# A change to a kernel

A Trainium2 kernel in raw Bass. Each change is traced through the code before it is run; then its result is given, and at the end why.

## The inputs

From the reference program:

~~~python
kernel_name = 'mk_flamingo_gated_d1_seqx_r8_21f7b5'
~~~

The reference program's inputs, by name, type and shape:

~~~text
x: float32 [64, 64, 256]
ctx_2048: float32 [64, 64, 256]
g_xattn: float32 [1]
g_ffn: float32 [1]
L0_xattn_Wq: float32 [256, 256]
L0_xattn_Wk: float32 [256, 256]
L0_xattn_Wv: float32 [256, 256]
L0_ffn_w_gate: float32 [1024, 256]
L0_ffn_w_up: float32 [1024, 256]
L0_ffn_w_down: float32 [256, 1024]
~~~

## The kernel

This version passes the check below. Parts that the changes do not touch are left out, as marked.

~~~python
import concourse.bass as bass
from concourse import mybir
from contextlib import ExitStack
F32 = mybir.dt.float32
F32R = mybir.dt.float32r
F16 = mybir.dt.float16
BF16 = mybir.dt.bfloat16
I32 = mybir.dt.int32
ALU = mybir.AluOpType
ACT = mybir.ActivationFunctionType
AX = mybir.AxisListType
BATCH, SEQ, DIM = 64, 64, 256
HEADS, HD = 32, 8
HIDDEN = 1024
P = 128
PAIRS = BATCH * SEQ // P
GROUP = 4
GROUPS = PAIRS // GROUP
KD = DIM // P
CH = HIDDEN // P
RND = 4
TPR = HEADS // 2 // RND
GRP_T = 8
# ... lines 24 to 29 stand in the diff
    [("D", 0, 0), ("D", 0, 1), ("D", 1, 0), ("D", 1, 1), ("D", 2, 0), ("D", 2, 1)],
    [("D", 3, 0), ("D", 3, 1), ("G", 0), ("U", 0), ("G", 1), ("U", 1)],
# ... lines 32 to 59 stand in the diff
            back = 2 if piece[0] == "D" else 1
            ok = self.looped or 0 <= self.grp - back < GROUPS
            out.append(piece if ok else None)
        return out
# ... lines 64 to 75 stand in the diff
    if not isinstance(value, int) or value > 0:
        eng.wait_ge(sem, value)
def flamingo_block(nc, x, ctx_in, g_attn, g_ffn, w_qkv, w_up, w_down, out):
    x_t = x.rearrange("(i t b) s d -> i t (b s) d", b=P // SEQ, t=2 * GROUP)
    c_t = ctx_in.rearrange("(i t b) s d -> i t (b s) d", b=P // SEQ, t=2 * GROUP)
    out_g = out.rearrange("(i g t b) s d -> i g (b s) t d", b=P // SEQ, t=GROUP, g=2)
    wqkv_d = w_qkv.rearrange("(k p) n -> p k n", p=P)
# ... lines 83 to 85 left out
    with stack:
        def sb(name, shape, dt=F32):
            return stack.enter_context(nc.sbuf_tensor(name, shape, dt))
        def sem(name):
            return stack.enter_context(nc.semaphore(name))
        wqkv_hi, wqkv_lo = (sb(f"wqkv_{n}", [P, KD, 3 * DIM], F32R) for n in ("hi", "lo"))
        wup_hi, wup_lo = (sb(f"wup_{n}", [P, KD, 2 * HIDDEN], F32R) for n in ("hi", "lo"))
        wdn_hi, wdn_lo = (sb(f"wdn_{n}", [P, CH, DIM], F32R) for n in ("hi", "lo"))
# ... lines 94 to 97 left out
        one_and_half = sb("one_and_half", [P, 1])
        eps = sb("eps", [P, 1])
        gates = sb("gates", [P, 2])
        tgates = sb("tgates", [P, 2])
        ffn_gate = sb("ffn_gate", [P, 1])
        xbuf = sb("xbuf", [P, 4, DIM])
        cbuf = sb("cbuf", [P, 4, DIM])
        st1, mv1, ve1, rstd1 = sb("st1", [P, 6]), sb("mv1", [P, 2]), sb("ve1", [P, 1]), sb("rstd1", [P, 1])
        st2, mv2, ve2, rstd2 = sb("st2", [P, 6]), sb("mv2", [P, 2]), sb("ve2", [P, 1]), sb("rstd2", [P, 1])
        spare = sb("spare", [P, 2])
        xn = sb("xn", [P, 2, DIM])
        tT_hi, tT_lo = (sb(f"tT_{n}", [P, 2 * KD, P], F32R) for n in ("hi", "lo"))
        sq = sb("sq", [P, 2 * DIM])
        ss, half_ms, rqk, nt = (sb(n, [P, 2 * HEADS]) for n in ("ss", "half_ms", "rqk", "nt"))
        qk32 = sb("qk32", [P, 2 * DIM])
        q4 = sb("q4", [P, HEADS, 4, HD], F16)
        k4 = sb("k4", [P, HEADS, 4, HD], F16)
        qT = sb("qT", [P, GRP_T, 2, SEQ], F16)
        kT = sb("kT", [P, GRP_T, 2, 2, SEQ], F16)
        parity = sb("parity", [P, 2])
        vrem = sb("vrem", [P, DIM])
        vn = sb("vn", [P, HEADS, 3, HD], BF16)
        vp_flat = sb("vp", [P, 4 * HEADS * VW], BF16)
        vp = vp_flat[:, :].rearrange("p (u t b a c) -> p u t b a c", u=2, b=2, a=2, c=VW)
        p32 = sb("p32", [P, RND, 512])
        p_hi = sb("p_hi", [P, RND, 512], F16)
        p_lo = sb("p_lo", [P, RND, 512], F16)
        oa = sb("oa", [P, HEADS, VW])
        asum = sb("asum", [P, DIM])
        rinv = sb("rinv", [P, HEADS])
# ... lines 128 to 147 stand in the diff
        S = {n: sem(n) for n in names}
        x_in = [S[f"x_in{i}"] for i in range(4)]
        c_in = [S[f"c_in{i}"] for i in range(4)]
        w_in = [S[f"w_in{i}"] for i in range(2)]
        pieces = [(wqkv_d[:, k, :], wqkv_hi[:, k, :], wqkv_lo[:, k, :]) for k in range(KD)]
        for k in range(KD):
            for u in range(2):
                c = slice(u * HIDDEN, (u + 1) * HIDDEN)
                pieces.append((wup_d[:, k, c], wup_hi[:, k, c], wup_lo[:, k, c]))
        for u in range(2):
            c = slice(4 * u, 4 * u + 4)
            flat = "p k n -> p (k n)"
            pieces.append((wdn_d[:, c, :], wdn_hi[:, c, :].rearrange(flat), wdn_lo[:, c, :].rearrange(flat)))
        QKV_PIECES, UP_PIECES = KD, 3 * KD
# ... lines 162 to 170 stand in the diff
            def load_weights(i):
                if i >= 2:
                    sp.wait_ge(S["w_lo"], i - 1)
                dst = staged(i)
                if i >= UP_PIECES:
                    dst = dst.rearrange("p (k n) -> p k n", n=DIM)
# ... lines 177 to 200 stand in the diff
            def product(o, left, right, first, last):
                (lh, ll), (rh, rl) = left, right
                mm(o, lh, rh, start=first, stop=False)
                mm(o, lh, rl, start=False, stop=False)
# ... lines 205 to 223 stand in the diff
                                       (wqkv_hi[:, k, col:col + DIM], wqkv_lo[:, k, col:col + DIM]),
# ... lines 225 to 236 stand in the diff
                    for g in range(GRP_T):
                        last = nc.tensor.transpose(ps[:, g * P:(g + 1) * P], rows[:, g, :], ident16[:, :])
# ... lines 239 to 248 stand in the diff
                    g = TPR * (r // 2) + tt
# ... lines 250 to 274 stand in the diff
                if piece is None:
                    return
                if piece[0] == "D":
                    _, j, part = piece
                    if (j, part) == (0, 0):
                        pe.wait_ge(S["h_hi_done"], s.group_count(CH, 1))
# ... lines 281 to 289 stand in the diff
                                       c == 0, c == CH - 1)
                    if part:
# ... lines 292 to 347 stand in the diff
            def split_weights(i):
# ... lines 349 to 392 stand in the diff
                    to = oa[rows, :, :].rearrange("p (g u a) c -> p g u (a c)", u=2, a=2)
                    g = TPR * (r // 2)
                    last = nc.scalar.activation(to[:, g:g + TPR, r % 2, :], o[:, :, b, :], ACT.Copy)
                last.then_inc(S["o_done"], 1)
            def ffn_event(s, i):
                piece = s.pieces()[i]
                if piece is None or piece[0] == "D":
                    return
# ... lines 401 to 412 stand in the diff
            for i in range(QKV_PIECES):
                split_weights(i)
# ... lines 415 to 456 stand in the diff
            slots(act, emit)
            act.wait_ge(S["out_stored"], 16 * GROUPS)
        @block.vector
        def _(dve):
            v = nc.vector
            v.memset(parity[:, :], 0.0).then_inc(S["parity_made"], 1)
            dve.wait_ge(S["parity_made"], 1)
            for j in range(4):
                last = v.memset(parity[32 * j:32 * j + 32, j % 2:j % 2 + 1], 1.0)
            last.then_inc(S["parity_made"], 1)
            v.memset(one_and_half[:, :], 1.5)
# ... lines 468 to 470 left out
            for a in range(2):
                last = v.memset(vp[SEQ * a:SEQ * (a + 1), :, :, :, a, 3 * HD:VW], 1.0)
            last.then_inc(S["zeroed"], 1)
            def split_weights(i):
                dve.wait_ge(S["w_hi"], i + 1)
                v.tensor_tensor(pieces[i][2], staged(i), pieces[i][1].bitcast(F32), ALU.subtract).then_inc(S["w_lo"], 1)
# ... lines 477 to 564 stand in the diff
                    return
                if piece[0] == "D":
                    _, j, part = piece
# ... lines 568 to 626 stand in the diff
        @block.gpsimd
        def _(pool):
            g = nc.gpsimd
            g.memset(eps[:, :], LN_EPS)
            g.memset(ident32[:, :], 0.0).then_inc(S["const_made"], 1)
            g.memset(ident16[:, :], 0.0).then_inc(S["const_made"], 1)
            pool.wait_ge(S["const_made"], 3)
# ... lines 634 to 661 stand in the diff
                piece = s.pieces()[i]
                if piece is None or piece[0] != "U":
# ... lines 664 to 680 stand in the diff
           L0_ffn_w_gate, L0_ffn_w_up, L0_ffn_w_down):
    import numpy as np
    import concourse.bacc as bacc
    from concourse.bass_utils import run_bass_kernel_spmd
    kv = np.concatenate([np.asarray(L0_xattn_Wk), np.asarray(L0_xattn_Wv)], axis=0)
    w_qkv = np.concatenate([np.asarray(L0_xattn_Wq), kv[0::2], kv[1::2]], axis=0).T
# ... lines 687 to 693 left out
    for name, a in arrays.items():
        a = arrays[name] = np.ascontiguousarray(a)
        args.append(nc.dram_tensor(name, a.shape, mybir.dt.from_np(a.dtype), kind="ExternalInput").ap())
    args.append(nc.dram_tensor("out", (BATCH, SEQ, DIM), F32, kind="ExternalOutput").ap())
# ... lines 698 to 700 left out
~~~

## The check

Each version is built for the chip and then run in the instruction-level simulator with its race detector on. The run must end, and the outputs must be finite and agree with the reference within bounds. A version can fail by a data race, a semaphore race, a deadlock, NaN or inf, wrong values, a read of memory that it has not written, or a refusal by the build. The simulator fills memory that was never written with NaN and refuses most reads of bytes that still belong to an earlier tile. The race detector takes semaphore waits and drains, with what follows from them, as order. Queue order serves between TensorE's matmuls and transposes, except in the row-tile case below; on another engine it does not order a compute instruction's write after an earlier compute instruction's read, whatever the distance. It also counts as data races, when nothing orders them, two engines on one PSUM bank and 32-partition quadrant, reads included; two matmuls from different row tiles of one tiling mode into one bank and quadrant; and two Pool instructions in which different Q7 cores both read or both write the same 16 partitions, the cores being counted from each operand's start partition. A wait on an engine's compute instruction covers its earlier compute instructions. Most reads of SBUF or PSUM bytes last written under another tensor's name are refused, padding included.

## Change 1, to the kernel above

~~~diff
--- before.py
+++ after.py
@@ -24,6 +24,8 @@
 VW = 3 * HD + 1
 LN_EPS, RMS_EPS = 1e-5, 1e-6
 RSQRT_BITS = float(0x5F3759DF - (1 << 22))
+POOL_ROUNDS = (1, 3)
+DVE_ROUNDS = tuple(r for r in range(RND) if r not in POOL_ROUNDS)
 NEWTON = 3
 SCALE = float(HD) ** -0.5
 FFN_PIECES = [
@@ -32,28 +34,24 @@
     [("G", 2), ("U", 2), ("G", 3), ("U", 3), ("G", 4), ("U", 4)],
     [("G", 5), ("U", 5), ("G", 6), ("U", 6), ("G", 7), ("U", 7)],
 ]
-class Slot:
-    def __init__(self, turn, half, q):
-        self.turn, self.half, self.q = turn, half, q
+class Step:
+    def __init__(self, turn, half, q, looped):
+        self.turn, self.half, self.q, self.looped = turn, half, q, looped
         self.grp = turn * 2 + half
-        self.looped = not isinstance(turn, int)
-    def count(self, per_pair, back, extra=0):
-        return self.grp * (GROUP * per_pair) + (per_pair * (self.q - back) + extra)
+    def back(self, n):
+        place = GROUP * self.half + self.q - n
+        turns, place = divmod(place, 2 * GROUP)
+        return Step(self.turn + turns if turns else self.turn, place // GROUP, place % GROUP, self.looped)
+    def exists(self):
+        return self.looped or 0 <= GROUP * self.grp + self.q < PAIRS
+    def done(self, back=0, per=1):
+        return self.grp * (GROUP * per) + per * (self.q - back + 1)
+    def part(self, n, per=RND):
+        return self.grp * (GROUP * per) + (per * self.q + n)
     def group_count(self, per_group, back, extra=0):
         return self.grp * per_group + (extra - per_group * back)
-    def has_pair(self, back):
-        return self.looped or 0 <= GROUP * self.grp + self.q - back < PAIRS
-    def buf(self, back, ring):
-        return (GROUP * self.half + self.q - back) % ring
-    def ffn_slot(self):
-        if self.q:
-            before = Slot(self.turn, self.half, self.q - 1)
-        elif self.half:
-            before = Slot(self.turn, 0, GROUP - 1)
-        else:
-            before = Slot(self.turn - 1, 1, GROUP - 1)
-        before.looped = self.looped
-        return before
+    def ring(self, n):
+        return (GROUP * self.half + self.q) % n
     def pieces(self):
         out = []
         for piece in FFN_PIECES[self.q]:
@@ -64,12 +62,15 @@
 def slots(eng, emit):
     two_groups = [(half, q) for half in range(2) for q in range(GROUP)]
     for half, q in two_groups:
-        emit(Slot(0, half, q))
+        emit(Step(0, half, q, False))
     with eng.Fori(1, GROUPS // 2) as turn:
         for half, q in two_groups:
-            emit(Slot(turn, half, q))
+            emit(Step(turn, half, q, True))
     for half, q in two_groups[:GROUP + 3]:
-        emit(Slot(GROUPS // 2, half, q))
+        emit(Step(GROUPS // 2, half, q, False))
+def run(work, pair, *more):
+    if pair.exists():
+        work(pair, *more)
 def head_pair(r, tt):
     return 2 * (TPR * (r // 2) + tt) + r % 2
 def wait(eng, sem, value):
@@ -128,20 +129,24 @@
         xr = sb("xr", [P, 8, DIM])
         yn = sb("yn", [P, 2, DIM])
         yT_hi, yT_lo = (sb(f"yT_{n}", [P, 2, KD, 512], F32R) for n in ("hi", "lo"))
-        hb = sb("hb", [P, 2, 512])
+        hb = sb("hb", [P, 3, 512])
         h_hi, h_lo = (sb(f"h_{n}", [P, CH, 512], F32R) for n in ("hi", "lo"))
         obuf = sb("obuf", [P, GROUP, DIM])
         bank = [stack.enter_context(nc.psum_tensor(f"bank{i}", [P, 512], F32)) for i in range(8)]
-        ffn_ps = bank[0:2]
-        tr_ps, qk_ps, v_ps, o_ps = bank[2], bank[3], bank[4], bank[5]
+        ffn_ps = bank[0:3]
+        tr_ps, qk_ps, o_ps = bank[3:6]
         s_ps = bank[6:8]
+        v_ps = tr_ps
+        y_ps = o_ps
         qT_ps, kT_ps = (b[:, :].bitcast(F16) for b in s_ps)
-        y_ps = v_ps
+        def ffn_bank(piece):
+            kind, n = piece[0], piece[1]
+            return ffn_ps[(n if kind == "D" else GROUP + 2 * n + (kind == "U")) % 3]
         names = """x_in0 x_in1 x_in2 x_in3 c_in0 c_in1 c_in2 c_in3 w_in0 w_in1 gate_in out_stored
             zeroed parity_made ident_made const_made w_hi w_lo tanh_g gate_half
             bn1 mv1_done ve1_done rstd1_done xn_done tr_done tT_hi_done tT_lo_done qk_done v_done
-            sq_done ss_done half_ms_done seeded newton nt1 nt2 nt3 norm_done hi_qk lo_qk qT_tr kT_tr qT_done kT_done
-            v1_done vrem_done v2_done v3_done vp_done s_done p32_done p_hi_done p_lo_done pv_done
+            sq_done ss_done half_ms_done seeded newton nt1 nt2 nt3 norm_done hi_qk lo_qk qT_tr kT_tr qT_done kT_even_done kT_odd_done
+            v1_done vrem_done v2_done v3_done vp_done s_done p32_done p_hi_done p_lo_done p_lo_pool pv_done
             o_done asum_done rinv_done attn_done x1_done bn2 mv2_done ve2_done rstd2_done yn_done
             y_tr yT_hi_done yT_lo_done up_done tanh_done gt_done h_done h_hi_done h_lo_done
             down_done out_ready""".split()
@@ -162,9 +167,9 @@
         def staged(i):
             return stage[:, i % 2, 0:pieces[i][1].shape[1]]
         def split_in_slot(s):
-            if s.looped or s.grp > 0 or s.q > 2:
+            if s.looped or s.grp > 0 or not 1 <= s.q <= 3:
                 return []
-            return [QKV_PIECES + 2 * s.q, QKV_PIECES + 2 * s.q + 1]
+            return [QKV_PIECES + 2 * s.q - 2, QKV_PIECES + 2 * s.q - 1]
         block = stack.enter_context(nc.Block())
         @block.sync
         def _(sp):
@@ -177,24 +182,24 @@
                 sp.dma_start(dst, pieces[i][0]).then_inc(w_in[i % 2], 16)
             def load_pair(s):
                 pair = GROUP * s.half + s.q
-                wait(sp, S["x1_done"], s.count(1, 3))
+                wait(sp, S["x1_done"], s.done(4))
                 sp.dma_start(xbuf[:, s.q, :], x_t[s.turn, pair, :, :]).then_inc(x_in[s.q], 16)
                 sp.dma_start(cbuf[:, s.q, :], c_t[s.turn, pair, :, :]).then_inc(c_in[s.q], 16)
-            load_pair(Slot(0, 0, 0))
+            load_pair(Step(0, 0, 0, False))
             load_weights(0)
             load_weights(1)
             for q in range(1, GROUP):
-                load_pair(Slot(0, 0, q))
+                load_pair(Step(0, 0, q, False))
             for col, g in enumerate((g_attn, g_ffn)):
                 sp.dma_start(gates[:, col:col + 1], g.partition_broadcast(P)).then_inc(S["gate_in"], 16)
             for i in range(2, len(pieces)):
                 load_weights(i)
             for q in range(GROUP):
-                load_pair(Slot(0, 1, q))
+                load_pair(Step(0, 1, q, False))
             with sp.Fori(1, GROUPS // 2) as turn:
                 for half in range(2):
                     for q in range(GROUP):
-                        load_pair(Slot(turn, half, q))
+                        load_pair(Step(turn, half, q, True))
         @block.tensor
         def _(pe):
             mm = nc.tensor.matmul
@@ -205,19 +210,18 @@
                 return mm(o, ll, rh, start=False, stop=last)
             def transposes(s):
                 pe.wait_ge(c_in[s.q], s.group_count(16, -1))
-                wait(pe, S["tT_lo_done"], s.count(1, 0))
-                pe.wait_ge(S["xn_done"], s.count(1, -1))
+                wait(pe, S["vrem_done"], s.done(1))
+                pe.wait_ge(S["xn_done"], s.done())
                 for k in range(KD):
-                    nc.tensor.transpose(tr_ps[:, k * P:(k + 1) * P], xn[:, s.buf(0, 2), k * P:(k + 1) * P],
+                    nc.tensor.transpose(tr_ps[:, k * P:(k + 1) * P], xn[:, s.ring(2), k * P:(k + 1) * P],
                                         ident32[:, :])
                 for k in range(KD):
                     last = nc.tensor.transpose(tr_ps[:, (KD + k) * P:(KD + k + 1) * P],
                                                cbuf[:, s.q, k * P:(k + 1) * P], ident32[:, :])
                 last.then_inc(S["tr_done"], 1)
             def project(s):
-                pe.wait_ge(S["tT_hi_done"], s.count(1, -1))
-                pe.wait_ge(S["tT_lo_done"], s.count(1, -1))
-                wait(pe, S["yT_lo_done"], s.count(1, 2))
+                pe.wait_ge(S["tT_hi_done"], s.done())
+                pe.wait_ge(S["tT_lo_done"], s.done())
                 def one(o, part, col):
                     for k in range(KD):
                         last = product(o, (tT_hi[:, KD * part + k, :], tT_lo[:, KD * part + k, :]),
@@ -225,12 +229,12 @@
                                        k == 0, k == KD - 1)
                     return last
                 one(v_ps[:, 0:DIM], 1, 2 * DIM).then_inc(S["v_done"], 1)
-                wait(pe, S["norm_done"], s.count(1, 0))
+                wait(pe, S["norm_done"], s.done(1))
                 one(qk_ps[:, 0:DIM], 0, 0)
                 one(qk_ps[:, DIM:2 * DIM], 1, DIM).then_inc(S["qk_done"], 1)
             def qk_transposes(s):
-                pe.wait_ge(S["lo_qk"], s.count(1, 0))
-                wait(pe, S["p_hi_done"], s.count(RND, 1) if s.has_pair(2) else 0)
+                pe.wait_ge(S["lo_qk"], s.done())
+                wait(pe, S["p_hi_done"], s.done(1, RND))
                 q_rows = q4[:, :, :, :].rearrange("p (g h) c d -> p g (h c d)", g=GRP_T)
                 k_rows = k4[:, :, :, :].rearrange("p (g h) c d -> p g (h c d)", g=GRP_T)
                 for rows, ps, done in ((q_rows, qT_ps, "qT_tr"), (k_rows, kT_ps, "kT_tr")):
@@ -239,10 +243,11 @@
                     last.then_inc(S[done], 1)
             def scores(s, r):
                 if r == 0:
-                    pe.wait_ge(S["qT_done"], s.count(1, 0))
-                    pe.wait_ge(S["kT_done"], s.count(1, 0))
+                    pe.wait_ge(S["qT_done"], s.done())
+                    pe.wait_ge(S["kT_even_done"], s.done())
+                    pe.wait_ge(S["kT_odd_done"], s.done())
                 if r >= 2:
-                    pe.wait_ge(S["p_hi_done"], s.count(RND, 1, r - 1))
+                    pe.wait_ge(S["p_hi_done"], s.part(r - 1))
                 o = s_ps[r % 2][:, :].rearrange("p (t b n) -> p t b n", t=TPR, b=2)
                 rows = slice(SEQ * (r % 2), SEQ * (r % 2) + SEQ)
                 for tt in range(TPR):
@@ -250,25 +255,28 @@
                     for b in range(2):
                         last = mm(o[:, tt, b, :], kT[rows, g, b, :, :].rearrange("p a m -> p (a m)"), qT[rows, g, b, :], start=True, stop=True)
                 last.then_inc(S["s_done"], 1)
-            def attend(s, back, r):
+            def attend(s, r):
                 if r == 0:
-                    pe.wait_ge(S["vp_done"], s.count(1, 0))
-                pe.wait_ge(S["p_lo_done"], s.count(RND, back, r + 1))
-                wait(pe, S["o_done"], s.count(RND, back, r))
+                    pe.wait_ge(S["vp_done"], s.done())
+                    wait(pe, S["yT_lo_done"], s.done(1))
+                else:
+                    pe.wait_ge(S["o_done"], s.part(r))
+                if r in POOL_ROUNDS:
+                    pe.wait_ge(S["p_lo_pool"], s.part(POOL_ROUNDS.index(r) + 1, len(POOL_ROUNDS)))
+                else:
+                    pe.wait_ge(S["p_lo_done"], s.part(DVE_ROUNDS.index(r) + 1, len(DVE_ROUNDS)))
                 o = o_ps[:, 0:TPR * 4 * VW].rearrange("p (t c) -> p t c", t=TPR)
                 for tt in range(TPR):
-                    values = vp[:, s.buf(back, 2), head_pair(r, tt), :, :, :].rearrange("p b a c -> p (b a) c")
+                    values = vp[:, s.ring(2), head_pair(r, tt), :, :, :].rearrange("p b a c -> p (b a) c")
                     cols = slice(tt * P, (tt + 1) * P)
                     mm(o[:, tt, :], p_hi[:, r, cols], values.rearrange("p a c -> p (a c)"), start=True, stop=False)
                     last = mm(o[:, tt, :].rearrange("p (a c) -> p a c", c=VW)[:, :, HD:VW],
                               p_lo[:, r, cols], values[:, :, HD:VW], start=False, stop=True)
                 last.then_inc(S["pv_done"], 1)
             def y_transposes(s):
-                pe.wait_ge(S["yn_done"], s.count(1, 1))
-                if s.has_pair(0):
-                    pe.wait_ge(S["vrem_done"], s.count(1, -1))
+                pe.wait_ge(S["yn_done"], s.done())
                 for k in range(KD):
-                    last = nc.tensor.transpose(y_ps[:, k * P:(k + 1) * P], yn[:, s.buf(2, 2), k * P:(k + 1) * P],
+                    last = nc.tensor.transpose(y_ps[:, k * P:(k + 1) * P], yn[:, s.ring(2), k * P:(k + 1) * P],
                                                ident32[:, :])
                 last.then_inc(S["y_tr"], 1)
             def ffn_piece(s, piece):
@@ -281,9 +289,9 @@
                         pe.wait_ge(S["h_lo_done"], s.group_count(CH, 1))
                         if not s.looped:
                             pe.wait_ge(S["w_lo"], len(pieces))
-                    if j >= 2 and part == 0:
-                        pe.wait_ge(S["out_ready"], s.group_count(GROUP, 2, j - 1))
-                    o = ffn_ps[j % 2][:, 0:DIM]
+                    if j >= 3 and part == 0:
+                        pe.wait_ge(S["out_ready"], s.group_count(GROUP, 2, j - 2))
+                    o = ffn_bank(piece)[:, 0:DIM]
                     tok = slice(j * P, (j + 1) * P)
                     for c in range(CH // 2 * part, CH // 2 * (part + 1)):
                         last = product(o, (h_hi[:, c, tok], h_lo[:, c, tok]), (wdn_hi[:, c, :], wdn_lo[:, c, :]),
@@ -292,56 +300,49 @@
                         last.then_inc(S["down_done"], 1)
                     return
                 up, c = piece[0] == "U", piece[1]
-                if c == 0:
-                    if not up:
-                        pe.wait_ge(S["yT_hi_done"], s.group_count(GROUP, 0))
-                        pe.wait_ge(S["yT_lo_done"], s.group_count(GROUP, 0))
-                        if not s.looped:
-                            pe.wait_ge(S["w_lo"], UP_PIECES)
-                    wait(pe, S["out_ready"], s.group_count(GROUP, 2, 4 if up else 3)
-                         if s.looped or s.grp > 1 else 0)
+                if c == 0 and not up:
+                    pe.wait_ge(S["yT_hi_done"], s.group_count(GROUP, 0))
+                    pe.wait_ge(S["yT_lo_done"], s.group_count(GROUP, 0))
+                    if not s.looped:
+                        pe.wait_ge(S["w_lo"], UP_PIECES)
+                n = 2 * c + up
+                if n < 3:
+                    wait(pe, S["out_ready"], s.group_count(GROUP, 2, n + 2) if s.looped or s.grp > 1 else 0)
+                elif up:
+                    pe.wait_ge(S["gt_done"], s.group_count(CH, 1, c))
                 else:
-                    pe.wait_ge(S["h_done" if up else "gt_done"], s.group_count(CH, 1, c))
+                    pe.wait_ge(S["h_done"], s.group_count(CH, 1, c - 1))
                 col = slice(up * HIDDEN + c * P, up * HIDDEN + (c + 1) * P)
                 half = 1 - s.half
                 for k in range(KD):
-                    last = product(ffn_ps[up][:, :], (wup_hi[:, k, col], wup_lo[:, k, col]),
+                    last = product(ffn_bank(piece)[:, :], (wup_hi[:, k, col], wup_lo[:, k, col]),
                                    (yT_hi[:, half, k, :], yT_lo[:, half, k, :]), k == 0, k == KD - 1)
                 last.then_inc(S["up_done"], 1)
             pe.wait_ge(S["ident_made"], 2)
             pe.wait_ge(S["zeroed"], 2)
             def emit(s):
-                f = s.ffn_slot()
+                first, proj, att, second, f = s, s.back(1), s.back(2), s.back(3), s.back(1)
                 X = f.pieces()
-                if s.has_pair(0):
-                    transposes(s)
-                if s.has_pair(1):
-                    qk_transposes(s)
+                if not s.looped and s.grp == 0 and s.q == 1:
+                    pe.wait_ge(S["w_lo"], QKV_PIECES)
+                run(project, proj)
+                run(y_transposes, second)
                 ffn_piece(f, X[0])
-                if s.has_pair(0):
-                    if not s.looped and s.grp + s.q == 0:
-                        pe.wait_ge(S["w_lo"], QKV_PIECES)
-                    project(s)
-                if s.has_pair(2):
-                    attend(s, 2, 2)
+                run(scores, att, 0)
+                run(scores, att, 1)
                 ffn_piece(f, X[1])
-                if s.has_pair(1):
-                    scores(s, 0)
-                    scores(s, 1)
-                if s.has_pair(2):
-                    attend(s, 2, 3)
+                run(attend, att, 0)
+                run(scores, att, 2)
                 ffn_piece(f, X[2])
+                run(attend, att, 1)
+                run(scores, att, 3)
                 ffn_piece(f, X[3])
-                if s.has_pair(1):
-                    scores(s, 2)
-                    scores(s, 3)
-                    attend(s, 1, 0)
+                run(transposes, first)
+                run(attend, att, 2)
                 ffn_piece(f, X[4])
-                if s.has_pair(1):
-                    attend(s, 1, 1)
+                run(attend, att, 3)
+                run(qk_transposes, proj)
                 ffn_piece(f, X[5])
-                if s.has_pair(2):
-                    y_transposes(s)
             slots(pe, emit)
         @block.scalar
         def _(act):
@@ -349,44 +350,41 @@
                 act.wait_ge(w_in[i % 2], 16 * (i // 2 + 1))
                 nc.scalar.activation(pieces[i][1], staged(i), ACT.Copy).then_inc(S["w_hi"], 1)
             def exps(s, r):
-                act.wait_ge(S["s_done"], s.count(RND, 1, r + 1))
+                act.wait_ge(S["s_done"], s.part(r + 1))
                 nc.scalar.activation(p32[:, r, :], s_ps[r % 2][:, :], ACT.Exp, scale=SCALE).then_inc(S["p32_done"], 1)
                 nc.scalar.activation(p_hi[:, r, :], s_ps[r % 2][:, :], ACT.Exp, scale=SCALE).then_inc(S["p_hi_done"], 1)
             def t_hi(s):
-                act.wait_ge(S["tr_done"], s.count(1, -1))
+                act.wait_ge(S["tr_done"], s.done())
                 nc.scalar.activation(tT_hi[:, :, :].rearrange("p k n -> p (k n)"), tr_ps[:, :],
                                      ACT.Copy).then_inc(S["tT_hi_done"], 1)
-            def v_and_squares(s):
-                act.wait_ge(S["v_done"], s.count(1, -1))
-                wait(act, S["vp_done"], s.count(1, 0))
+            def v_first(s):
+                act.wait_ge(S["v_done"], s.done())
+                wait(act, S["vp_done"], s.done(1))
                 nc.scalar.activation(vn[:, :, 1, :], v_ps[:, 0:DIM].rearrange("p (h d) -> p h d", d=HD),
                                      ACT.Copy).then_inc(S["v1_done"], 1)
-                act.wait_ge(S["qk_done"], s.count(1, -1))
+            def squares(s):
+                act.wait_ge(S["qk_done"], s.done())
                 nc.scalar.activation(sq[:, :], qk_ps[:, :], ACT.Square, scale=float(HD) ** -0.5).then_inc(S["sq_done"], 1)
             def v_second(s):
-                act.wait_ge(S["vrem_done"], s.count(1, -1))
+                act.wait_ge(S["vrem_done"], s.done())
                 nc.scalar.activation(vn[:, :, 2, :], vrem[:, :].rearrange("p (h d) -> p h d", d=HD),
                                      ACT.Copy).then_inc(S["v2_done"], 1)
             def y_hi(s):
-                act.wait_ge(S["y_tr"], s.count(1, 1))
-                j = (s.q - 2) % GROUP
-                half = s.half if s.q >= 2 else 1 - s.half
-                nc.scalar.activation(yT_hi[:, half, :, j * P:(j + 1) * P],
+                act.wait_ge(S["y_tr"], s.done())
+                nc.scalar.activation(yT_hi[:, s.half, :, s.q * P:(s.q + 1) * P],
                                      y_ps[:, 0:DIM].rearrange("p (k n) -> p k n", k=KD),
                                      ACT.Copy).then_inc(S["yT_hi_done"], 1)
             def take_qk(s):
-                act.wait_ge(S["qT_tr"], s.count(1, 0))
+                act.wait_ge(S["qT_tr"], s.done())
                 nc.scalar.activation(qT[:, :, :, :].rearrange("p g b n -> p (g b n)"), qT_ps[:, :],
                                      ACT.Copy).then_inc(S["qT_done"], 1)
-                act.wait_ge(S["kT_tr"], s.count(1, 0))
-                for a in range(2):
-                    last = nc.scalar.activation(kT[:, :, :, a, :], kT_ps[:, :].rearrange("p (g b m) -> p g b m", b=2, m=SEQ),
-                                                ACT.Copy, scale=parity[:, a:a + 1])
-                last.then_inc(S["kT_done"], 1)
-            def take_o(s, back, r):
-                act.wait_ge(S["pv_done"], s.count(RND, back, r + 1))
+                act.wait_ge(S["kT_odd_done"], s.done())
+                nc.scalar.activation(kT[:, :, :, 0, :], kT_ps[:, :].rearrange("p (g b m) -> p g b m", b=2, m=SEQ),
+                                     ACT.Copy, scale=parity[:, 0:1]).then_inc(S["kT_even_done"], 1)
+            def take_o(s, r):
+                act.wait_ge(S["pv_done"], s.part(r + 1))
                 if r == 0:
-                    wait(act, S["rinv_done"], s.count(1, 1))
+                    wait(act, S["rinv_done"], s.done(1))
                 for b in range(2):
                     rows = slice(SEQ * b, SEQ * (b + 1))
                     o = o_ps[rows, 0:TPR * 4 * VW].rearrange("p (t b c) -> p t b c", t=TPR, b=2)
@@ -401,12 +399,12 @@
                 c = piece[1]
                 if piece[0] == "G":
                     act.wait_ge(S["up_done"], s.group_count(2 * CH, 1, 2 * c + 1))
-                    wait(act, S["h_lo_done"], s.group_count(CH, 1, c - 1))
-                    nc.scalar.activation(hb[:, c % 2, :], ffn_ps[0][:, :], ACT.Tanh,
+                    wait(act, S["h_lo_done"], s.group_count(CH, 1, max(c - 2, 0)))
+                    nc.scalar.activation(hb[:, c % 3, :], ffn_bank(piece)[:, :], ACT.Tanh,
                                          scale=0.5).then_inc(S["tanh_done"], 1)
                 else:
                     act.wait_ge(S["h_done"], s.group_count(CH, 1, c + 1))
-                    nc.scalar.activation(h_hi[:, c, :], hb[:, c % 2, :], ACT.Copy).then_inc(S["h_hi_done"], 1)
+                    nc.scalar.activation(h_hi[:, c, :], hb[:, c % 3, :], ACT.Copy).then_inc(S["h_hi_done"], 1)
             def store_out(s):
                 act.wait_ge(S["out_ready"], s.group_count(GROUP, 1))
                 act.dma_start(out_g[s.turn - 1, s.half, :, :, :], obuf[:, :, :]).then_inc(S["out_stored"], 16)
@@ -415,42 +413,32 @@
             act.wait_ge(S["gate_in"], 32)
             nc.scalar.activation(tgates[:, :], gates[:, :], ACT.Tanh).then_inc(S["tanh_g"], 1)
             def emit(s):
-                f = s.ffn_slot()
+                first, proj, att, second, f = s, s.back(1), s.back(2), s.back(3), s.back(1)
                 down = s.looped or f.grp >= 2
-                if s.has_pair(0):
-                    t_hi(s)
-                if s.has_pair(1):
-                    take_qk(s)
+                run(take_qk, att)
+                run(v_first, proj)
+                run(squares, proj)
+                run(y_hi, second)
                 ffn_event(f, 0)
-                if s.has_pair(0):
-                    v_and_squares(s)
-                if s.has_pair(2):
-                    take_o(s, 2, 2)
+                run(exps, att, 0)
+                run(exps, att, 1)
+                run(v_second, proj)
                 ffn_event(f, 1)
-                if s.has_pair(1):
-                    exps(s, 0)
-                if s.has_pair(0):
-                    v_second(s)
-                if s.has_pair(1):
-                    exps(s, 1)
-                if s.has_pair(2):
-                    take_o(s, 2, 3)
+                run(take_o, att, 0)
                 ffn_event(f, 2)
+                run(exps, att, 2)
+                run(take_o, att, 1)
                 ffn_event(f, 3)
+                run(exps, att, 3)
                 if down and f.q == 1:
                     store_out(f)
-                if s.has_pair(1):
-                    exps(s, 2)
-                    take_o(s, 1, 0)
-                    exps(s, 3)
+                run(t_hi, first)
+                run(take_o, att, 2)
                 ffn_event(f, 4)
-                if s.has_pair(1):
-                    take_o(s, 1, 1)
+                run(take_o, att, 3)
                 ffn_event(f, 5)
                 if down and f.q == 2:
                     act.wait_ge(S["out_stored"], f.group_count(16, 1))
-                if s.has_pair(2):
-                    y_hi(s)
                 for i in split_in_slot(s):
                     split_weights(i)
             act.wait_ge(S["parity_made"], 2)
@@ -477,88 +465,86 @@
             def first_stats(s):
                 dve.wait_ge(x_in[s.q], s.group_count(16, -1))
                 v.bn_stats(st1[:, :], xbuf[:, s.q, :]).then_inc(S["bn1"], 1)
-                dve.wait_ge(S["bn1"], s.count(1, -1))
+                dve.wait_ge(S["bn1"], s.done())
                 v.memset(spare[:, 0:1], 0.0)
                 v.bn_aggr(mv1[:, :], st1[:, :]).then_inc(S["mv1_done"], 1)
             def first_norm(s):
-                dve.wait_ge(S["rstd1_done"], s.count(1, -1))
-                v.tensor_scalar(xn[:, s.buf(0, 2), :], xbuf[:, s.q, :], mv1[:, 0:1], rstd1[:, 0:1],
+                dve.wait_ge(S["rstd1_done"], s.done())
+                v.tensor_scalar(xn[:, s.ring(2), :], xbuf[:, s.q, :], mv1[:, 0:1], rstd1[:, 0:1],
                                 ALU.subtract, ALU.mult).then_inc(S["xn_done"], 1)
             def t_lo(s):
-                dve.wait_ge(S["tT_hi_done"], s.count(1, -1))
+                dve.wait_ge(S["tT_hi_done"], s.done())
                 flat = "p k n -> p (k n)"
                 v.tensor_tensor(tT_lo[:, :, :].rearrange(flat), tr_ps[:, :],
                                 tT_hi[:, :, :].rearrange(flat).bitcast(F32), ALU.subtract).then_inc(S["tT_lo_done"], 1)
             def v_rest(s):
-                dve.wait_ge(S["v1_done"], s.count(1, -1))
+                dve.wait_ge(S["v1_done"], s.done())
                 v.tensor_tensor(vrem[:, :].rearrange("p (h d) -> p h d", d=HD),
                                 v_ps[:, 0:DIM].rearrange("p (h d) -> p h d", d=HD), vn[:, :, 1, :],
                                 ALU.subtract).then_inc(S["vrem_done"], 1)
             def sums_of_squares(s):
-                dve.wait_ge(S["sq_done"], s.count(1, -1))
+                dve.wait_ge(S["sq_done"], s.done())
                 v.tensor_reduce(ss[:, :], sq[:, :].rearrange("p (h d) -> p h d", d=HD), AX.X, ALU.add).then_inc(S["ss_done"], 1)
-                dve.wait_ge(S["ss_done"], s.count(1, -1))
+                dve.wait_ge(S["ss_done"], s.done())
                 v.tensor_scalar(half_ms[:, :], ss[:, :], RMS_EPS, 0.5, ALU.add, ALU.mult).then_inc(S["half_ms_done"], 1)
-                dve.wait_ge(S["half_ms_done"], s.count(1, -1))
+                dve.wait_ge(S["half_ms_done"], s.done())
                 v.tensor_scalar(rqk[:, :].bitcast(I32), half_ms[:, :].bitcast(I32), -0.5, RSQRT_BITS,
                                 ALU.mult, ALU.add).then_inc(S["seeded"], 1)
             def qk_norm(s):
-                dve.wait_ge(S["newton"], s.count(NEWTON, -1))
+                dve.wait_ge(S["newton"], s.done(0, NEWTON))
                 v.tensor_tensor(qk32[:, :].rearrange("p (h d) -> p h d", d=HD),
                                 qk_ps[:, :].rearrange("p (h d) -> p h d", d=HD),
                                 rqk[:, :].unsqueeze(2).broadcast_to([P, 2 * HEADS, HD]), ALU.mult).then_inc(S["norm_done"], 1)
             def qk_parts(s):
-                dve.wait_ge(S["norm_done"], s.count(1, -1))
+                dve.wait_ge(S["norm_done"], s.done())
                 qk = qk32[:, :].rearrange("p (w h d) -> p w h d", w=2, d=HD)
                 for w, (rows, slots_) in enumerate(((q4, slice(0, 2)), (k4, slice(0, 4, 2)))):
                     v.tensor_copy(rows[:, :, slots_, :],
                                   qk[:, w, :, :].unsqueeze(2).broadcast_to([P, HEADS, 2, HD])).then_inc(S["hi_qk"], 1)
-                dve.wait_ge(S["hi_qk"], s.count(2, -1))
+                dve.wait_ge(S["hi_qk"], s.done(0, 2))
                 for w, (rows, slots_) in enumerate(((q4, slice(2, 4)), (k4, slice(1, 4, 2)))):
                     hi = rows[:, :, 0, :]
                     last = v.tensor_tensor(rows[:, :, slots_, :], qk[:, w, :, :].unsqueeze(2).broadcast_to([P, HEADS, 2, HD]),
                                            hi.unsqueeze(2).broadcast_to([P, HEADS, 2, HD]), ALU.subtract)
                 last.then_inc(S["lo_qk"], 1)
             def lay_out_values(s):
-                dve.wait_ge(S["v3_done"], s.count(1, -1))
-                wait(dve, S["pv_done"], s.count(RND, 1))
+                dve.wait_ge(S["v3_done"], s.done())
+                wait(dve, S["pv_done"], s.done(2, RND))
                 for a in range(2):
                     for b in range(2):
                         src = vn[SEQ * b:SEQ * (b + 1), :, :, :].rearrange("p (t a) c d -> p t a (c d)", a=2)
-                        last = v.tensor_copy(vp[SEQ * a:SEQ * (a + 1), s.buf(0, 2), :, b, a, 0:3 * HD], src[:, :, a, :])
+                        last = v.tensor_copy(vp[SEQ * a:SEQ * (a + 1), s.ring(2), :, b, a, 0:3 * HD], src[:, :, a, :])
                 last.then_inc(S["vp_done"], 1)
             def p_rest(s, r):
-                dve.wait_ge(S["p_hi_done"], s.count(RND, 1, r + 1))
+                dve.wait_ge(S["p_hi_done"], s.part(r + 1))
                 v.tensor_tensor(p_lo[:, r, :], p32[:, r, :], p_hi[:, r, :], ALU.subtract).then_inc(S["p_lo_done"], 1)
             def attention_sums(s):
-                dve.wait_ge(S["o_done"], s.count(RND, 1))
+                dve.wait_ge(S["o_done"], s.done(0, RND))
                 parts = oa[:, :, 0:3 * HD].rearrange("p h (c d) -> p h d c", d=HD)
                 v.tensor_reduce(asum[:, :].rearrange("p (h d) -> p h d", d=HD), parts, AX.X, ALU.add).then_inc(S["asum_done"], 1)
                 v.reciprocal(rinv[:, :], oa[:, :, 3 * HD]).then_inc(S["rinv_done"], 1)
             def residual(s):
-                dve.wait_ge(S["rinv_done"], s.count(1, 1))
+                dve.wait_ge(S["rinv_done"], s.done())
                 a3 = asum[:, :].rearrange("p (h d) -> p h d", d=HD)
                 v.tensor_tensor(a3, a3, rinv[:, :].unsqueeze(2).broadcast_to([P, HEADS, HD]), ALU.mult).then_inc(S["attn_done"], 1)
-                dve.wait_ge(S["attn_done"], s.count(1, 1))
-                x1 = xr[:, s.buf(2, 8), :]
-                v.scalar_tensor_tensor(out=x1, in0=asum[:, :], scalar=tgates[:, 0:1], in1=xbuf[:, s.buf(2, 4), :],
+                dve.wait_ge(S["attn_done"], s.done())
+                x1 = xr[:, s.ring(8), :]
+                v.scalar_tensor_tensor(out=x1, in0=asum[:, :], scalar=tgates[:, 0:1], in1=xbuf[:, s.q, :],
                                        op0=ALU.mult, op1=ALU.add).then_inc(S["x1_done"], 1)
-                dve.wait_ge(S["x1_done"], s.count(1, 1))
+                dve.wait_ge(S["x1_done"], s.done())
                 v.bn_stats(st2[:, :], x1).then_inc(S["bn2"], 1)
-                dve.wait_ge(S["bn2"], s.count(1, 1))
+                dve.wait_ge(S["bn2"], s.done())
                 v.memset(spare[:, 1:2], 0.0)
                 v.bn_aggr(mv2[:, :], st2[:, :]).then_inc(S["mv2_done"], 1)
             def second_norm(s):
-                dve.wait_ge(S["rstd2_done"], s.count(1, 1))
-                v.tensor_scalar(yn[:, s.buf(2, 2), :], xr[:, s.buf(2, 8), :], mv2[:, 0:1], rstd2[:, 0:1],
+                dve.wait_ge(S["rstd2_done"], s.done())
+                v.tensor_scalar(yn[:, s.ring(2), :], xr[:, s.ring(8), :], mv2[:, 0:1], rstd2[:, 0:1],
                                 ALU.subtract, ALU.mult).then_inc(S["yn_done"], 1)
             def y_lo(s):
-                dve.wait_ge(S["yT_hi_done"], s.count(1, 1))
-                j = (s.q - 2) % GROUP
-                half = s.half if s.q >= 2 else 1 - s.half
-                cols = slice(j * P, (j + 1) * P)
-                v.tensor_tensor(yT_lo[:, half, :, cols], y_ps[:, 0:DIM].rearrange("p (k n) -> p k n", k=KD),
-                                yT_hi[:, half, :, cols].bitcast(F32), ALU.subtract).then_inc(S["yT_lo_done"], 1)
+                dve.wait_ge(S["yT_hi_done"], s.done())
+                cols = slice(s.q * P, (s.q + 1) * P)
+                v.tensor_tensor(yT_lo[:, s.half, :, cols], y_ps[:, 0:DIM].rearrange("p (k n) -> p k n", k=KD),
+                                yT_hi[:, s.half, :, cols].bitcast(F32), ALU.subtract).then_inc(S["yT_lo_done"], 1)
             def ffn_event(s, i):
                 piece = s.pieces()[i]
                 if piece is None:
@@ -568,59 +554,51 @@
                     if part:
                         dve.wait_ge(S["down_done"], s.group_count(GROUP, 2, j + 1))
                         pair = GROUP * s.half + j
-                        v.scalar_tensor_tensor(out=obuf[:, j, :], in0=ffn_ps[j % 2][:, 0:DIM], scalar=ffn_gate[:, 0:1],
+                        v.scalar_tensor_tensor(out=obuf[:, j, :], in0=ffn_bank(piece)[:, 0:DIM], scalar=ffn_gate[:, 0:1],
                                                in1=xr[:, pair, :], op0=ALU.mult, op1=ALU.add).then_inc(S["out_ready"], 1)
                     return
                 c = piece[1]
-                buf = hb[:, c % 2, :]
+                buf = hb[:, c % 3, :]
                 if piece[0] == "G":
                     dve.wait_ge(S["tanh_done"], s.group_count(CH, 1, c + 1))
-                    v.scalar_tensor_tensor(out=buf, in0=buf, scalar=1.0, in1=ffn_ps[0][:, :],
+                    v.scalar_tensor_tensor(out=buf, in0=buf, scalar=1.0, in1=ffn_bank(piece)[:, :],
                                            op0=ALU.add, op1=ALU.mult).then_inc(S["gt_done"], 1)
                 else:
                     dve.wait_ge(S["up_done"], s.group_count(2 * CH, 1, 2 * c + 2))
                     dve.wait_ge(S["gt_done"], s.group_count(CH, 1, c + 1))
-                    v.tensor_tensor(buf, buf, ffn_ps[1][:, :], ALU.mult).then_inc(S["h_done"], 1)
+                    v.tensor_tensor(buf, buf, ffn_bank(piece)[:, :], ALU.mult).then_inc(S["h_done"], 1)
             for i in range(QKV_PIECES):
                 split_weights(i)
             dve.wait_ge(S["tanh_g"], 1)
             v.tensor_scalar(ffn_gate[:, :], tgates[:, 1:2], 0.5, None, ALU.mult).then_inc(S["gate_half"], 1)
             dve.wait_ge(S["gate_half"], 1)
+            def take_k(s):
+                dve.wait_ge(S["kT_tr"], s.done())
+                v.tensor_scalar(kT[:, :, :, 1, :], kT_ps[:, :].rearrange("p (g b m) -> p g b m", b=2, m=SEQ),
+                                parity[:, 1:2], None, ALU.mult).then_inc(S["kT_odd_done"], 1)
             def emit(s):
-                f = s.ffn_slot()
-                front, back, end = s.has_pair(0), s.has_pair(1), s.has_pair(2)
-                if front:
-                    first_stats(s)
-                    first_norm(s)
-                    t_lo(s)
+                first, proj, att, second, f = s, s.back(1), s.back(2), s.back(3), s.back(1)
+                run(second_norm, second)
+                run(take_k, att)
+                run(v_rest, proj)
+                run(y_lo, second)
+                run(sums_of_squares, proj)
                 ffn_event(f, 0)
-                if front:
-                    v_rest(s)
-                    sums_of_squares(s)
+                run(first_stats, first)
+                run(p_rest, att, 0)
                 ffn_event(f, 1)
-                if back:
-                    p_rest(s, 0)
-                    p_rest(s, 1)
-                if end:
-                    attention_sums(s)
+                run(first_norm, first)
+                run(lay_out_values, proj)
                 ffn_event(f, 2)
-                if end:
-                    residual(s)
-                if front:
-                    qk_norm(s)
-                    qk_parts(s)
+                run(p_rest, att, 2)
                 ffn_event(f, 3)
-                if end:
-                    second_norm(s)
-                if front:
-                    lay_out_values(s)
-                if back:
-                    p_rest(s, 2)
-                    p_rest(s, 3)
+                run(qk_norm, proj)
+                run(qk_parts, proj)
+                run(t_lo, first)
                 ffn_event(f, 4)
+                run(attention_sums, att)
                 ffn_event(f, 5)
-                if end:
-                    y_lo(s)
+                run(residual, att)
                 for i in split_in_slot(s):
                     split_weights(i)
             slots(dve, emit)
@@ -634,28 +612,27 @@
             for ident in (ident32, ident16):
                 g.affine_select(out=ident[:, :], in_=ident[:, :], compare_op=ALU.not_equal, fill=1.0, base=0,
                                 pattern=[[-1, P]], channel_multiplier=1).then_inc(S["ident_made"], 1)
-            def rstd(s, back, mv, ve, r, names):
+            def rstd(s, mv, ve, r, names):
                 got, mid, done = names
-                pool.wait_ge(S[got], s.count(1, back - 1))
+                pool.wait_ge(S[got], s.done())
                 g.tensor_tensor(ve[:, :], mv[:, 1:2], eps[:, 0:1], ALU.add).then_inc(S[mid], 1)
-                pool.wait_ge(S[mid], s.count(1, back - 1))
+                pool.wait_ge(S[mid], s.done())
                 g.tensor_tensor(r[:, :], ve[:, :], neg_half[:, 0:1], ALU.pow).then_inc(S[done], 1)
-            def newton_steps(s):
-                for n in range(NEWTON):
-                    if n == 0:
-                        pool.wait_ge(S["seeded"], s.count(1, -1))
-                    else:
-                        pool.wait_ge(S["newton"], s.count(NEWTON, 0, n))
-                    g.tensor_tensor(nt[:, :], half_ms[:, :], rqk[:, :], ALU.mult).then_inc(S["nt1"], 1)
-                    pool.wait_ge(S["nt1"], s.count(NEWTON, 0, n + 1))
-                    g.tensor_tensor(nt[:, :], nt[:, :], rqk[:, :], ALU.mult).then_inc(S["nt2"], 1)
-                    pool.wait_ge(S["nt2"], s.count(NEWTON, 0, n + 1))
-                    g.tensor_tensor(nt[:, :], one_and_half[:, 0:1].broadcast_to([P, 2 * HEADS]), nt[:, :],
-                                    ALU.subtract).then_inc(S["nt3"], 1)
-                    pool.wait_ge(S["nt3"], s.count(NEWTON, 0, n + 1))
-                    g.tensor_tensor(rqk[:, :], rqk[:, :], nt[:, :], ALU.mult).then_inc(S["newton"], 1)
+            def newton(s, n):
+                if n == 0:
+                    pool.wait_ge(S["seeded"], s.done())
+                else:
+                    pool.wait_ge(S["newton"], s.part(n, NEWTON))
+                g.tensor_tensor(nt[:, :], half_ms[:, :], rqk[:, :], ALU.mult).then_inc(S["nt1"], 1)
+                pool.wait_ge(S["nt1"], s.part(n + 1, NEWTON))
+                g.tensor_tensor(nt[:, :], nt[:, :], rqk[:, :], ALU.mult).then_inc(S["nt2"], 1)
+                pool.wait_ge(S["nt2"], s.part(n + 1, NEWTON))
+                g.tensor_tensor(nt[:, :], one_and_half[:, 0:1].broadcast_to([P, 2 * HEADS]), nt[:, :],
+                                ALU.subtract).then_inc(S["nt3"], 1)
+                pool.wait_ge(S["nt3"], s.part(n + 1, NEWTON))
+                g.tensor_tensor(rqk[:, :], rqk[:, :], nt[:, :], ALU.mult).then_inc(S["newton"], 1)
             def v_third(s):
-                pool.wait_ge(S["v2_done"], s.count(1, -1))
+                pool.wait_ge(S["v2_done"], s.done())
                 g.tensor_tensor(vn[:, :, 0, :], vrem[:, :].rearrange("p (h d) -> p h d", d=HD), vn[:, :, 2, :],
                                 ALU.subtract).then_inc(S["v3_done"], 1)
             def h_rest(s, i):
@@ -664,17 +641,22 @@
                     return
                 c = piece[1]
                 pool.wait_ge(S["h_hi_done"], s.group_count(CH, 1, c + 1))
-                g.tensor_tensor(h_lo[:, c, :], hb[:, c % 2, :], h_hi[:, c, :].bitcast(F32), ALU.subtract).then_inc(S["h_lo_done"], 1)
+                g.tensor_tensor(h_lo[:, c, :], hb[:, c % 3, :], h_hi[:, c, :].bitcast(F32), ALU.subtract).then_inc(S["h_lo_done"], 1)
+            def p_rest(s, r):
+                pool.wait_ge(S["p_hi_done"], s.part(r + 1))
+                g.tensor_tensor(p_lo[:, r, :], p32[:, r, :], p_hi[:, r, :], ALU.subtract).then_inc(S["p_lo_pool"], 1)
             def emit(s):
-                f = s.ffn_slot()
-                if s.has_pair(0):
-                    rstd(s, 0, mv1, ve1, rstd1, ("mv1_done", "ve1_done", "rstd1_done"))
-                    newton_steps(s)
-                    v_third(s)
+                first, proj, att, second, f = s, s.back(1), s.back(2), s.back(3), s.back(1)
+                run(rstd, first, mv1, ve1, rstd1, ("mv1_done", "ve1_done", "rstd1_done"))
+                run(newton, proj, 0)
+                run(v_third, proj)
+                run(p_rest, att, 1)
+                run(newton, proj, 1)
                 h_rest(f, 1)
-                if s.has_pair(2):
-                    rstd(s, 2, mv2, ve2, rstd2, ("mv2_done", "ve2_done", "rstd2_done"))
+                run(newton, proj, 2)
+                run(p_rest, att, 3)
                 h_rest(f, 3)
+                run(rstd, att, mv2, ve2, rstd2, ("mv2_done", "ve2_done", "rstd2_done"))
                 h_rest(f, 5)
             slots(pool, emit)
 def kernel(x, ctx_2048, g_xattn, g_ffn, L0_xattn_Wq, L0_xattn_Wk, L0_xattn_Wv,
~~~

### Trace

1. Hunks, in order.
- Constants: `POOL_ROUNDS = (1, 3)`, `DVE_ROUNDS = (0, 2)`.
- `Slot` becomes `Step`, whose `back`, `done`, `part`, `ring` carry counts and indices.
- `hb` has three buffers. FFN uses banks 0-2, tr/v share 3, qk has 4, o/y share 5, s has 6 and 7.
- New semaphores: `kT_even_done`, `kT_odd_done`, `p_lo_pool`. Weight splits move to slots 1-3.
- PE, ACT, DVE and Pool now run pair k (`first`), k-1 (`proj`), k-2 (`att`), k-3 (`second`) in slot k, with FFN from step k-1. DVE makes half of `kT`. Pool makes `p_lo` rounds 1 and 3.

2. Counts. With pair index i, `done()` is i+1, `done(1)` is i, and `part(n, per)` is per·i+n. At turn 1, half 0, q 0, `back(3)` has place -3, hence turn 0, half 1, q 1: pair 5 of slot 8, correct. Slot 1 has att = -1, which `exists` rejects. The tail runs slots 32-38. Pair 31 is `second` at slot 34; the last step f = 37 has group 9, q 1, which does D3 of group 7 and `store_out`. The final wait of 16·8 is met.

3. Bank 3: can `transposes(k)` overwrite v too early? It has `wait(pe, S["vrem_done"], s.done(1))`, pair k-1's `v_rest`, itself after `v1_done`. `project(k-1)` overwrites tr after `tT_lo_done`, and `t_lo` follows `t_hi`. Both directions are ordered, and ACT and DVE never read together.

4. Bank 5: `y_transposes(k-3)` has only the wait on `yn_done`. Does that cover `take_o` round 3 of k-3? `yn_done` follows rstd2, mv2, x1, then `attention_sums`, which waits `o_done` at `done(0, RND)`, all four rounds. Then `attend(k-2, 0)` waits `yT_lo_done` at k-2, that is y_lo of k-3, after y_hi. Later rounds wait `o_done` at `part(r)`. Ordered.

5. Banks 6 and 7. `qk_transposes(k-1)` waits `p_hi_done` at 4(k-1), all of k-2; the p32 read precedes it on ACT. DVE `take_k` reads bank 7 after `kT_tr`; ACT reads bank 7 only after `kT_odd_done`. Score round 0 waits for qT and both kT halves. Rounds 2 and 3 wait `part(1)`, `part(2)`. Bank 6 holds rows 0-63 scores and bank 7 rows 64-127, so different row tiles do not share a bank. The old kT is read by scores of k-3, earlier on PE than `kT_tr` of k-2; the Trainium skill states that matmuls complete in program order.

6. Who wrote `parity` before DVE reads `parity[:, 1:2]`? DVE's own memsets, before its `zeroed` increment. PE waits `zeroed` 2 before everything, and `take_k` waits `kT_tr`. One incrementer of `zeroed` is left out, but the printed DVE increment closes the order if, as named, two increments make the total. ACT also waits `parity_made` 2. The new `tensor_scalar` reads one PSUM tensor as fp16 with an fp32 pointer scalar and writes SBUF; the skill allows any aligned dtype for PSUM reads.

7. FFN banks: D0-D3 take 0,1,2,0; G0 1, U0 2, G1 0, U1 1, G2 2, U2 0, and so on. G0, U0, G1 wait `out_ready` extra 2, 3, 4, exactly D1, D2, D3. U1 over G0 waits `gt_done` 1. G2 over U0 waits `h_done` 1. At c=7, G7 (bank 0) replaces U5 and waits `h_done` 6; U7 (bank 1) replaces G6 and waits `gt_done` 7. D0 waits all `h_hi_done`, hence all banks are read out. D3 over D0 waits `out_ready` extra 1. No reuse is open.

8. `hb` ring: tanh c waits `h_lo_done` extra `max(c-2, 0)`. c=3 needs 1, which is c=0's last reader; c=7 needs 5, c=4's. c=0..2 need the whole former group, the base (grp-1)·8. Pool's `h_lo` follows `h_hi`, so ACT's own earlier read is covered too.

9. `p_lo`: round 0 waits `p_lo_done` 2i+1, round 2 waits 2i+2; rounds 1 and 3 the same on `p_lo_pool`. Each semaphore has one incrementing engine, so no count is met by the wrong engine. Overwriting p_lo, p32 or p_hi in the next slot follows `s_done` from scores issued after all four `attend`s on PE, which waited for the p_lo writers. Pool's operands are all in SBUF and start at partition 0.

10. Other rings. `vp` of k-1 waits `pv_done` 4(k-2), so pair k-3 is done with the ring. `vn` waits `vp_done` k-1. q4 and k4: `sq_done` follows `qk_done(k-1)`, after `qk_transposes(k-2)` on PE. `xr`: D0 of group g reads at slot 4g+9, and pair 4g+8 writes at slot 4g+10 after DVE's wait on `attn_done`, which covers earlier DVE work. Pair 4g+11 writes at 4g+13, after D3 at 4g+10. Before `bn_aggr` rewrites mv1 or mv2, `bn1` or `bn2` waits cover the norms' reads. Before `bn_stats`, DVE already waited `rstd1_done` or `rstd2_done` of the former pair. For xbuf, `load_pair` waits x1 of i-4. `obuf` reuse follows ACT's `out_stored` wait, since D0 needs later `h_hi` increments.

11. Deadlock, middle slot. PE passes project and y transposes (yn from DVE's first instruction, whose rstd2 Pool issued in the former slot). Scores 0 and 1 feed exps. `attend` 0 needs DVE `p_rest` 0. `attend` 1 needs Pool's `p_rest` 1, behind rstd (mv1, DVE before it), newton 0 (`sums_of_squares`) and `v_third` (ACT `v_second` after exps 1): none needs attend 1. Round 2 needs `take_o` 1 and DVE `p_rest` 2; round 3 needs Pool's `p_rest` 3, behind newton 2 and `h_rest` 1, both earlier. `transposes(first)` needs `first_norm` after E1. ACT's `t_hi` sits before `take_o` 2, and `transposes` precedes `attend` 2. `qk_transposes` needs `qk_parts`, before `t_lo`.

12. Could Pool's `rstd(att)`, waiting for DVE's end-of-slot `residual`, stall FFN? Only `h_rest` 5 lies behind it. In slot q=2, tanh G4 needs U1's h_lo, which is the previous slot's h5; G7 needs U4's, again the previous slot's. DVE's E5 needs gt and X5 only. D0 of the next slot needs U7's h5, which needs `attend` 3 of the slot before. No cycle.

13. Start-up: PE waits `w_lo` QKV at slot 1, and DVE splits those before slots. Pieces 2-7 split in slots 1-3; loading piece 7 needs `w_lo` 6, the end of slot 2. Pair 4's load comes after, before slot 4. G0 first runs in slot 6. The first D is in slot 9, looped, without the `w_lo` wait, but its `h_lo_done` wait follows DVE work after slot 3. No read of unwritten weights.

14. Space: the printed tensors come to about 195 KiB per partition with stage taken as 8 KiB; the growth is 2 KiB, far from 208 KiB.

15. Weighing: no fault found. The riskiest new access is `y_transposes` into bank 5 without a direct wait on `o_done`; `dve.wait_ge(S["o_done"], s.done(0, RND))` behind `yn_done` closes it. The left-out `zeroed` increment is a small doubt. The forecast is a pass.

Verdict before the run: it passes the check (chance of passing: 85 in 100).

### Result

The version passed the check.

## Why change 1 passed

A near version failed with a data race:

~~~text
PsumBankConflict: PSUM bank conflict (core 0): Activation READ(bank7) and the earlier DVE READ(bank7) both use PSUM bank 7, partitions 0-31, and nothing orders them: the earlier instruction is DVE instruction #39 and engine Activation is only synchronized with DVE instructions through #35.
[cut]
~~~

From that version to this one:

~~~diff
--- before.py
+++ after.py
@@ -379,5 +379,5 @@
                 nc.scalar.activation(qT[:, :, :, :].rearrange("p g b n -> p (g b n)"), qT_ps[:, :],
                                      ACT.Copy).then_inc(S["qT_done"], 1)
-                act.wait_ge(S["kT_tr"], s.done())
+                act.wait_ge(S["kT_odd_done"], s.done())
                 nc.scalar.activation(kT[:, :, :, 0, :], kT_ps[:, :].rearrange("p (g b m) -> p g b m", b=2, m=SEQ),
                                      ACT.Copy, scale=parity[:, 0:1]).then_inc(S["kT_even_done"], 1)
~~~

Bank 7 is where it could most easily have broken. The change shares the copy of `kT_ps` out between two engines: DVE's `take_k` writes half 1 of `kT`, ACT's `take_qk` writes half 0, and both read the whole of that bank. DVE starts after `kT_tr`. ACT then waits `act.wait_ge(S["kT_odd_done"], s.done())`, which only DVE's read increments, so the reads follow each other. `scores` waits for both `kT_even_done` and `kT_odd_done` before PE overwrites the bank.

In the near version that line waited for `kT_tr`, the event that also releases DVE, so the two reads had no order. The message names an Activation READ and an earlier DVE READ of bank 7, partitions 0-31, with Activation synchronized only through DVE instruction #35 while the other read is #39. They are the `kT_ps` reads: in the printed code `take_k` holds DVE's only read of bank 7, and the single differing line governs ACT's.

The rule comes from the check and the message: two engines on one bank and quadrant must be ordered, reads included. The Trainium skill's PSUM page agrees: an overlapping ScalarE read and VectorE read raise `PSUM_COLLISION` and mostly return wrong data. What the near version would do on a chip was not run.

The trace in hindsight. The forecast was right. Step 5 decided it: "ACT reads bank 7 only after `kT_odd_done`" is exactly the order that the near version lacked. The recounted values hold: FFN banks 0,1,2,0 for D0-D3 and 1,2,0,1 for G0, U0, G1, U1; five `h_lo` pieces before tanh 7; `w_lo` 6 before the load of piece 7; about 195 KiB of SBUF. Step 6 rested on one `zeroed` increment in left-out lines, and step 14 took the size of `stage` as 8 KiB; the pass settles both as far as the check goes. Step 15 named bank 5 the riskiest access; that is sound, but the near version's fault lay in bank 7.

To carry over. When a change splits the copy-out of one PSUM bank and quadrant between ScalarE and VectorE, check that the second reader waits for the first reader's completion; a shared wait on the TensorE producer leaves two unordered reads of one bank and quadrant.
